# A change to a kernel

A Trainium2 kernel in Tile for eight cores. Each change is traced through the code before it is run; then its result is given, and at the end why.

## The inputs

From the reference program:

~~~python
kernel_name = 'mk_metaformer_d1_conv_nchw256_42d1e8'
~~~

The reference program's inputs, by name, type and shape, before any split over the cores:

~~~text
x: bfloat16 [4, 256, 64, 64]
L0_conv_wq: bfloat16 [64, 256]
L0_conv_bq: bfloat16 [64]
L0_conv_wk: bfloat16 [64, 256]
L0_conv_bk: bfloat16 [64]
L0_conv_wv: bfloat16 [256, 256]
L0_conv_bv: bfloat16 [256]
L0_ffn_attention_mask: bfloat16 [8, 1, 1, 4096]
L0_ffn_wr: bfloat16 [256, 1]
L0_ffn_br: bfloat16 [1]
L0_ffn_w1: bfloat16 [256, 1024]
L0_ffn_b1: bfloat16 [1024]
L0_ffn_w2: bfloat16 [1024, 256]
L0_ffn_b2: bfloat16 [256]
~~~

## The kernel

This version passes the check below.

~~~python
from contextlib import ExitStack
import concourse.bass as bass
from concourse import mybir
from concourse.masks import make_identity
from concourse.libnrt import PhysicalAddress, get_dma_mask_from_physical, logical_to_physical_core_id
F32 = mybir.dt.float32
BF = mybir.dt.bfloat16
ALU = mybir.AluOpType
ACTF = mybir.ActivationFunctionType
AX = mybir.AxisListType
GROUPS = [list(range(8))]
NROUND = 8
NWAY = 8
NT = NWAY - 1
N0 = 12
SAFE = (1e-30, 1e30)
KVW = 4 * 258 + 2 * 128
PE = mybir.EngineType.PE
DVE = mybir.EngineType.DVE
ACT = mybir.EngineType.Activation
POOL = mybir.EngineType.Pool
SP = mybir.EngineType.SP
def route(arm, rank):
    phys = logical_to_physical_core_id(arm.logical - arm.logical % 8 + rank, arm.node_id_4)
    pa = PhysicalAddress.from_phys(phys, node_id=arm.node_id_4)
    return dict(pid=pa.pnc, routing_id=pa.rid, dma_engine_mask=get_dma_mask_from_physical(int(arm) % 128, phys))
def arrivals(arm, senders):
    me = int(arm) % 128
    base = arm.logical - arm.logical % 8
    total = 0
    for r in senders:
        src = logical_to_physical_core_id(base + r, arm.node_id_4)
        total += bin(get_dma_mask_from_physical(src, me)).count("1")
    return total
def input_shard_spec():
    return {"x": (("core_a", "core_b"), None, None, None)}
def kernel(tc, ins, outs):
    nc = tc.nc
    with tc.manual_schedule(engines={PE, DVE, ACT, POOL}):
        ok = _kernel(tc, nc, ins, outs, False)
        with tc.If(ok == 0, preferred_fallthrough_block=True):
            _kernel(tc, nc, ins, outs, True)
def _kernel(tc, nc, ins, outs, guarded):
    x, out = ins["x"], outs[0]
    wq, bq = ins["L0_conv_wq"], ins["L0_conv_bq"]
    wk = ins["L0_conv_wk"]
    wv, bv = ins["L0_conv_wv"], ins["L0_conv_bv"]
    wr, br = ins["L0_ffn_wr"], ins["L0_ffn_br"]
    w1, b1 = ins["L0_ffn_w1"], ins["L0_ffn_b1"]
    w2, b2 = ins["L0_ffn_w2"], ins["L0_ffn_b2"]
    dq = nc.sync
    pid_s = dq.partition_id()
    pid_v = nc.vector.partition_id()
    half = pid_s % 2
    batch_v = pid_v // 2
    with ExitStack() as es:
        cp = es.enter_context(tc.sbuf_pool(name="const", bufs=1))
        wp = es.enter_context(tc.sbuf_pool(name="work", bufs=2))
        att = tc.sbuf_pool(name="att", bufs=1)
        at = att.__enter__()
        pre = tc.sbuf_pool(name="pre", bufs=1)
        pp = pre.__enter__()
        wvs = pp.tile([128, 2, 256], BF, name="wvs")
        nc.scalar.dma_start(out=wvs[:], in_=wv[:, :].rearrange("(t p) c -> p t c", p=128))
        wrv = pp.tile([128, 2], BF, name="wrv")
        wqk = pp.tile([128, 256], BF, name="wqk")
        nc.scalar.dma_start(out=wqk[0:64, :], in_=wk[:, :])
        nc.scalar.dma_start(out=wqk[64:128, :], in_=wq[:, :])
        nc.gpsimd.dma_start(out=wrv[:], in_=wr[:, 0].rearrange("(t p) -> p t", p=128), allow_slow_non_contiguous=True)
        wrb = cp.tile([128, 256], BF, name="wrb")
        nc.gpsimd.dma_start(out=wrb[:], in_=wr[:, 0].partition_broadcast(128))
        xs = pp.tile([128, 2, 2048], BF, name="xs")
        for g in range(4):
            dq.dma_start(
                out=xs[:, :, g * 512 : (g + 1) * 512].rearrange("p h (a b) -> p h a b", b=64),
                in_=x[0].rearrange("(h p) a b -> p h a b", p=128)[:, :, bass.ds(half * 32 + g * 8, 8), :],
            )
        bqd = cp.tile([128, 1], BF, name="bqd")
        dq.dma_start(out=bqd[0:64, :], in_=bq[:].unsqueeze(1))
        dq.dma_start(out=bqd[64:128, :], in_=bq[:].unsqueeze(1))
        bvb = cp.tile([128, 256], BF, name="bvb")
        dq.dma_start(out=bvb[:], in_=bv[:].partition_broadcast(128))
        brb = cp.tile([128, 1], BF, name="brb")
        dq.dma_start(out=brb[:], in_=br[:].partition_broadcast(128))
        xt = pp.tile([128, 16, 256], BF, name="xt")
        for h in range(2):
            dq.dma_start_transpose(xt[:, :, h * 128 : (h + 1) * 128], xs[:, h, :])
        w1s = cp.tile([128, 2, 1024], BF, name="w1s")
        dq.dma_start(out=w1s[:], in_=w1[:, :].rearrange("(t p) h -> p t h", p=128))
        w2s = cp.tile([128, 8, 256], BF, name="w2s")
        dq.dma_start(out=w2s[:], in_=w2[:, :].rearrange("(t p) d -> p t d", p=128))
        b1s = cp.tile([128, 8], BF, name="b1s")
        dq.dma_start(out=b1s[:], in_=b1[:].rearrange("(t p) -> p t", p=128), allow_slow_non_contiguous=True)
        b2s = cp.tile([128, 2], BF, name="b2s")
        dq.dma_start(out=b2s[:], in_=b2[:].rearrange("(t p) -> p t", p=128), allow_slow_non_contiguous=True)
        warm = cp.tile([128, 512], BF, name="warm")
        nc.vector.memset(warm[:], 0.0)
        warm2 = cp.tile([128, 1], BF, name="warm2")
        nc.scalar.activation(out=warm2[:], in_=warm[:, 0:1], func=ACTF.Exp)
        ident = cp.tile([128, 128], BF, name="ident")
        make_identity(nc, ident[:])
        ones = cp.tile([128, 128], BF, name="ones")
        nc.gpsimd.memset(ones[:], 1.0)
        nhalf = cp.tile([128, 8], F32, name="nhalf")
        nc.gpsimd.memset(nhalf[:], -0.5)
        kvo = [at.tile([128, KVW], BF, name=f"kvo{g}") for g in range(4)]
        kvr = [at.tile([128, KVW], BF, name=f"kvr{g}") for g in range(4)]
        for g in range(4):
            nc.gpsimd.memset(kvo[g][:, 0:1032].rearrange("p (a b) -> p a b", b=258)[:, :, 257:258], 1.0)
        def v_of(mt):
            t = (kvo if mt < 16 else kvr)[(mt % 16) // 4]
            return t[:, (mt % 4) * 258 : (mt % 4) * 258 + 258]
        def k_of(pair):
            t = (kvo if pair < 8 else kvr)[(pair % 8) // 2]
            return t[:, 1032 + (pair % 2) * 128 : 1032 + (pair % 2) * 128 + 128]
        qT = cp.tile([128, 2048], BF, name="qT")
        xT = at.tile([128, 16, 256], F32, name="xT")
        uT = cp.tile([128, 4, 2, 512], BF, name="uT")
        baseT = cp.tile([128, 4, 2, 512], BF, name="baseT")
        uu = cp.tile([128, 4, 2, 4, 128], BF, name="uu")
        bb = cp.tile([128, 4, 2, 4, 128], BF, name="bb")
        wmine = cp.tile([128, 17], F32, name="wmine")
        lrs = cp.tile([128, 16], F32, name="lrs")
        yT = cp.tile([128, 2, 2048], BF, name="yT")
        first = ExitStack()
        psy = first.enter_context(tc.psum_pool(name="ps_y", bufs=1, reuse_waits="tile"))
        psx = first.enter_context(tc.psum_pool(name="ps_x", bufs=1, reuse_waits="tile"))
        def pair_tile(shape, dt, name):
            return psx.tile(shape, dt, name=name, tag="pair", bufs=3)
        for i in range(9):
            pw = pair_tile([128, 512], F32, "pw")
            nc.tensor.matmul(pw[:], lhsT=warm[:, 0:128], rhs=warm[:], start=True, stop=True)
        wb = cp.tile([128, 2, 385], BF, name="wb")
        x2 = pp.tile([128, 2, 2048], BF, name="x2")
        rstd = pp.tile([128, 16], F32, name="rstd")
        turns = [0]
        pst = psy.tile([128, 16, 2], F32, name="pst", tag="pst")
        def square(g):
            sl = slice(g * 512, (g + 1) * 512)
            nc.vector.tensor_tensor(out=x2[:, 0, sl], in0=xs[:, 0, sl], in1=xs[:, 0, sl], op=ALU.mult)
        def sums(g):
            for j in range(4 * g, 4 * g + 4):
                sj = slice(j * 128, (j + 1) * 128)
                for k, src in enumerate([xs, x2]):
                    for h in range(2):
                        nc.tensor.matmul(
                            pst[:, j, k : k + 1], lhsT=src[:, h, sj], rhs=ones[:, 0:1],
                            start=(j == 0 and k == 0 and h == 0), stop=(k == 1 and h == 1), skip_group_check=True,
                        )
        def scales(a, b):
            sl = slice(a, b)
            t0 = wp.tile([128, b - a], F32, name=f"t0_{b - a}")
            nc.vector.tensor_copy(out=t0[:], in_=pst[:, sl, 0])
            yield
            t1 = wp.tile([128, b - a], F32, name=f"t1_{b - a}")
            nc.vector.tensor_tensor(out=t1[:], in0=t0[:], in1=t0[:], op=ALU.mult)
            yield
            t2 = wp.tile([128, b - a], F32, name=f"t2_{b - a}")
            nc.vector.scalar_tensor_tensor(
                out=t2[:], in0=pst[:, sl, 1], scalar=256.0, in1=t1[:], op0=ALU.mult, op1=ALU.subtract
            )
            yield
            nc.vector.tensor_scalar(out=t2[:], in0=t2[:], scalar1=0.0, scalar2=65536e-6, op0=ALU.max, op1=ALU.add)
            nc.gpsimd.tensor_tensor(out=rstd[:, sl], in0=t2[:], in1=nhalf[:, 0 : b - a], op=ALU.pow)
        for g in range(4):
            sl = slice(g * 512, (g + 1) * 512)
            nc.scalar.activation(out=x2[:, 1, sl], in_=xs[:, 1, sl], func=ACTF.Square)
            if g == 3:
                nc.scalar.activation(out=x2[:, 0, sl], in_=xs[:, 0, sl], func=ACTF.Square)
        rs = cp.tile([128, 3], F32, name="rs")
        wc = pp.tile([128, 3, 256], BF, name="wc")
        wsrc = [wqk[:], wvs[:, 0, :], wvs[:, 1, :]]
        wsum = cp.tile([128, 1], F32, name="wsum")
        wrh = pp.tile([128, 2], BF, name="wrh")
        for i in (1, 2, 0):
            nc.vector.reduce_sum(rs[:, i : i + 1], wsrc[i], axis=AX.X)
        nc.vector.reduce_sum(wsum[:], wrb[:], axis=AX.X)
        nc.vector.tensor_scalar(out=rs[:], in0=rs[:], scalar1=1.0 / 256, scalar2=None, op0=ALU.mult)
        nc.gpsimd.tensor_scalar(out=wsum[:], in0=wsum[:], scalar1=1.0 / 256, scalar2=None, op0=ALU.mult)
        nc.gpsimd.tensor_scalar(out=wrh[:], in0=wrv[:], scalar1=wsum[:], scalar2=None, op0=ALU.subtract)
        for i in (1, 2, 0):
            nc.vector.tensor_scalar(
                out=wc[:, i, :], in0=wsrc[i], scalar1=rs[:, i : i + 1], scalar2=256.0, op0=ALU.subtract, op1=ALU.mult
            )
        square(0)
        pts = []
        for h in range(2):
            pt = pair_tile([128, 384], BF, "pt") if h else psy.tile([128, 384], BF, name="pt", tag="pk")
            for i in (1, 2, 0):
                nc.tensor.transpose(pt[:, i * 128 : (i + 1) * 128], wc[:, i, h * 128 : (h + 1) * 128], ident[:])
            pts.append(pt)
        pvr = pair_tile([128, 2], F32, "pvr")
        for h in range(2):
            for i in range(2):
                nc.tensor.matmul(
                    pvr[:, h : h + 1], lhsT=wc[:, i + 1, h * 128 : (h + 1) * 128], rhs=wrh[:, i : i + 1],
                    start=(i == 0), stop=(i == 1),
                )
        sums(0)
        nc.vector.tensor_copy(out=wb[:, 0, 0:384], in_=pts[0][:])
        sc = scales(0, 4)
        next(sc)
        nc.vector.tensor_copy(out=wb[:, 1, 0:384], in_=pts[1][:])
        next(sc)
        nc.vector.tensor_copy(out=wb[:, :, 384], in_=pvr[:])
        next(sc)
        square(1)
        next(sc, None)
        square(2)
        def project(pr):
            ps = pair_tile([128, 2, 512], F32, "psx")
            for j in range(2):
                sl = slice((pr * 2 + j) * 128, (pr * 2 + j + 1) * 128)
                for h in range(2):
                    nc.tensor.matmul(
                        ps[:, j, 0:385], lhsT=xs[:, h, sl], rhs=wb[:, h, :], start=(h == 0), stop=(h == 1)
                    )
            return pr, ps
        def evict(pr, ps):
            r2 = rstd[:, pr * 2 : pr * 2 + 2]
            kk = wp.tile([128, 2, 64], BF, name="kk", bufs=6)
            nc.vector.tensor_tensor(
                out=kk[:], in0=ps[:, :, 0:64], in1=r2.unsqueeze(2).to_broadcast([128, 2, 64]), op=ALU.mult
            )
            qq = wp.tile([128, 2, 2, 64], BF, name="qq", bufs=6)
            nc.vector.tensor_tensor(
                out=qq[:], in0=ps[:, :, 64:128].unsqueeze(2).to_broadcast([128, 2, 2, 64]),
                in1=r2.unsqueeze(2).unsqueeze(3).to_broadcast([128, 2, 2, 64]), op=ALU.mult,
            )
            for j in range(2):
                mt = pr * 2 + j
                nc.scalar.activation(
                    out=v_of(mt)[:, 0:257], in_=ps[:, j, 128:385], func=ACTF.Copy, scale=rstd[:, mt : mt + 1]
                )
            return kk, qq
        def turn(kqs, pk=None):
            if pk is None:
                pk = psy.tile([128, 768], BF, name="pk", tag=["pk", "pst"][turns[0] % 2])
                turns[0] += 1
            for i, (kk, qq) in enumerate(kqs):
                nc.tensor.transpose(pk[:, i * 128 : (i + 1) * 128], kk[:].rearrange("p a b -> p (a b)"), ident[:])
                for j in range(2):
                    nc.tensor.transpose(
                        pk[:, 256 + (i * 2 + j) * 128 : 256 + (i * 2 + j + 1) * 128],
                        qq[:, j].rearrange("p a b -> p (a b)"), ident[:],
                    )
            return pk
        def unturn(g, pk):
            nc.vector.tensor_copy(out=kvo[g][:, 1032:1288], in_=pk[:, 0:256])
            nc.vector.tensor_scalar(
                out=qT[:, g * 512 : (g + 1) * 512], in0=pk[:, 256:768], scalar1=bqf[:], scalar2=None, op0=ALU.add
            )
        bqf = cp.tile([128, 1], F32, name="bqf")
        sums(1)
        pend = [project(0)]
        sc = scales(4, 8)
        next(sc)
        next(sc)
        nc.vector.tensor_copy(out=bqf[:], in_=bqd[:])
        next(sc)
        pend.append(project(1))
        kqs = [evict(*pend.pop(0))]
        next(sc, None)
        sums(2)
        sums(3)
        pend.append(project(2))
        kqs.append(evict(*pend.pop(0)))
        sc = scales(8, 16)
        next(sc)
        pks = [turn(kqs[0:2])]
        next(sc)
        next(sc)
        next(sc, None)
        pend.append(project(3))
        kqs.append(evict(*pend.pop(0)))
        unturn(0, pks[0])
        for p in range(4, 8):
            pend.append(project(p))
            kqs.append(evict(*pend.pop(0)))
            if p % 2 == 0:
                pk = turn(kqs[p - 2 : p])
            else:
                unturn(p // 2 - 1, pk)
        def scores(ch, b, s=None, pt=None, neg=None):
            if s is None:
                s = pss.tile([128, 4, 512], F32, name="s")
            sh = s if isinstance(s, list) else [s[:, 0:2, :], s[:, 2:4, :]]
            qs = slice(ch * 512, (ch + 1) * 512)
            for pr in range(2):
                for u in range(2):
                    nc.tensor.matmul(
                        sh[pr][:, u, :], lhsT=k_of(b * 2 + pr)[u * 64 : u * 64 + 64, :],
                        rhs=qT[u * 64 : u * 64 + 64, qs], start=True, stop=(neg is None), skip_group_check=True,
                    )
            if neg is not None:
                for j in range(4):
                    for nt in range(4):
                        nc.tensor.matmul(
                            s[:, j, nt * 128 : (nt + 1) * 128], lhsT=neg[:, nt : nt + 1].to_broadcast([128, 128]),
                            rhs=ident[:], start=False, stop=True, skip_group_check=True,
                        )
            if pt is None:
                pt = wp.tile([128, 4, 512], BF, name="pexp", bufs=3)
            for pr in range(2):
                nc.scalar.activation(
                    out=pt[:, pr * 2 : pr * 2 + 2, :], in_=sh[pr], func=ACTF.Exp
                )
            return ch, b, pt
        begun = None if guarded else scores(0, 0, [pair_tile([128, 2, 512], F32, "s0")[:] for _ in range(2)])
        kqs.append(evict(*pend.pop(0)))
        first.close()
        bank = es.enter_context(ExitStack())
        low = bank.enter_context(tc.psum_pool(name="ps_low", bufs=1, reuse_waits="tile"))
        def bank_tile(shape, dt, name, at):
            return low.tile(shape, dt, name=name, tag=f"b{at}")
        def later_constants():
            nc.gpsimd.iota(
                jj[:], pattern=[[1, NT]], base=1, channel_multiplier=0, allow_small_or_imprecise_dtypes=True
            )
            nc.vector.tensor_copy(out=brf[:], in_=brb[:])
            nc.vector.tensor_scalar(out=wrc[:], in0=wrb[:], scalar1=wsum[:], scalar2=None, op0=ALU.subtract)
            bnd = cp.tile([128, 1], F32, name="bnd")
            nc.vector.tensor_tensor_reduce(
                out=junk[:], in0=wrc[:], in1=wrc[:], scale=256.0, scalar=1e-30, op0=ALU.mult, op1=ALU.add,
                accum_out=bnd[:],
            )
            nc.gpsimd.tensor_tensor(out=bnd[:], in0=bnd[:], in1=nhalf[:, 0:1], op=ALU.pow)
            nc.vector.tensor_scalar(out=binv[:], in0=bnd[:], scalar1=1.0 / 2.02, scalar2=None, op0=ALU.mult)
            nc.vector.tensor_scalar(out=grid[:], in0=jj[:], scalar1=1.0 / NWAY, scalar2=None, op0=ALU.mult)
            nc.vector.memset(lo0[:], 0.0)
            for ti in range(16):
                nc.vector.tensor_tensor_reduce(
                    out=junk[:], in0=xT[:, ti, :], in1=wrc[:], scale=1.0, scalar=0.0, op0=ALU.mult, op1=ALU.add,
                    accum_out=xw[:, ti : ti + 1],
                )
        jj = cp.tile([128, NT], F32, name="jj")
        grid = cp.tile([128, NT], F32, name="grid")
        brf = cp.tile([128, 1], F32, name="brf")
        wrc = cp.tile([128, 256], F32, name="wrc")
        junk = cp.tile([128, 256], F32, name="junk")
        junka = cp.tile([128, 256], BF, name="junka")
        binv = cp.tile([128, 1], F32, name="binv")
        lo0 = cp.tile([128, 1], F32, name="lo0")
        xw = cp.tile([128, 16], F32, name="xw")
        every = cp.tile([128, 8, 17], F32, name="every")
        def exchange():
            with tc.collective(replica_groups=GROUPS, shared_outs=[every[:]], sems=1) as cc:
                (recv,) = cc.sems
                n = cc.remote_dma_broadcast_einops(every[:], wmine[:], remote_sem=recv, repeat="R p f -> S p R f")
                cc.wait_inc(recv, n, acquire=[every[:]])
        def post(ch, acc):
            last = ch == 3
            lr = lrs[:, ch * 4 : ch * 4 + 4]
            tt = cp.tile([128, 4, 256], F32, name="tt", bufs=2)
            mean = wp.tile([128, 4], F32, name="mean")
            rsd = wp.tile([128, 4], F32, name="rsd")
            dot = wp.tile([128, 4], F32, name="dot")
            s1 = wp.tile([128, 4], F32, name="s1")
            s2 = wp.tile([128, 4], F32, name="s2")
            ve = wp.tile([128, 4], F32, name="ve")
            sq = wp.tile([128, 4], F32, name="sq")
            sl = slice(ch * 4, ch * 4 + 4)
            def dots(nt):
                nc.vector.scalar_tensor_tensor(
                    out=dot[:, nt : nt + 1], in0=acc[nt][:, 256:257], scalar=lr[:, nt : nt + 1],
                    in1=xw[:, ch * 4 + nt : ch * 4 + nt + 1], op0=ALU.mult, op1=ALU.add,
                )
            def spread(a, b):
                nc.vector.scalar_tensor_tensor(
                    out=ve[:, a:b], in0=s2[:, a:b], scalar=256.0, in1=sq[:, a:b], op0=ALU.mult, op1=ALU.subtract
                )
                nc.vector.tensor_scalar(out=ve[:, a:b], in0=ve[:, a:b], scalar1=65536e-5, scalar2=None, op0=ALU.max)
                nc.gpsimd.tensor_tensor(out=rsd[:, a:b], in0=ve[:, a:b], in1=nhalf[:, 0 : b - a], op=ALU.pow)
            for nt in range(4):
                c = slice(nt, nt + 1)
                nc.vector.reciprocal(out=lr[:, c], in_=acc[nt][:, 257:258])
                if nt:
                    dots(nt - 1)
                nc.vector.scalar_tensor_tensor(
                    out=tt[:, nt, :], in0=acc[nt][:, 0:256], scalar=lr[:, c], in1=xT[:, ch * 4 + nt, :],
                    op0=ALU.mult, op1=ALU.add, accum_out=s1[:, c],
                )
                if last:
                    nc.scalar.activation(out=junka[:], in_=tt[:, nt, :], func=ACTF.Square, accum_out=s2[:, c])
            dots(3)
            if not last:
                for nt in range(4):
                    nc.vector.tensor_tensor_reduce(
                        out=junk[:], in0=tt[:, nt, :], in1=tt[:, nt, :], scale=1.0, scalar=0.0, op0=ALU.mult, op1=ALU.add,
                        accum_out=s2[:, nt : nt + 1],
                    )
            early = 2 if last else 0
            if last:
                p = slice(0, 2)
                nc.gpsimd.tensor_tensor(out=sq[:, p], in0=s1[:, p], in1=s1[:, p], op=ALU.mult)
                nc.gpsimd.tensor_scalar(
                    out=ve[:, p], in0=s2[:, p], scalar1=256.0, scalar2=65536e-5, op0=ALU.mult, op1=ALU.add
                )
                nc.gpsimd.tensor_tensor(out=ve[:, p], in0=ve[:, p], in1=sq[:, p], op=ALU.subtract)
                nc.gpsimd.tensor_scalar(out=ve[:, p], in0=ve[:, p], scalar1=65536e-5, scalar2=None, op0=ALU.max)
                nc.gpsimd.tensor_tensor(out=rsd[:, p], in0=ve[:, p], in1=nhalf[:, 0:2], op=ALU.pow)
            nc.vector.tensor_tensor(out=sq[:, early:4], in0=s1[:, early:4], in1=s1[:, early:4], op=ALU.mult)
            nc.vector.tensor_scalar(
                out=sq[:, early:4], in0=sq[:, early:4], scalar1=65536e-5, scalar2=None, op0=ALU.subtract
            )
            if last:
                spread(2, 4)
                safe = wp.tile([128, 16], F32, name="safe")
                nc.vector.tensor_scalar(out=safe[:], in0=lrs[:], scalar1=SAFE[0], scalar2=None, op0=ALU.is_gt)
                nc.vector.scalar_tensor_tensor(
                    out=safe[:], in0=lrs[:], scalar=SAFE[1], in1=safe[:], op0=ALU.is_lt, op1=ALU.mult,
                    accum_out=wmine[:, 16:17],
                )
            else:
                spread(0, 4)
            nc.vector.scalar_tensor_tensor(
                out=wmine[:, sl], in0=dot[:], scalar=256.0, in1=rsd[:], op0=ALU.mult, op1=ALU.mult
            )
            if last:
                exchange()
            def normalise():
                nc.vector.tensor_scalar(out=mean[:], in0=s1[:], scalar1=1.0 / 256, scalar2=None, op0=ALU.mult)
                nc.vector.tensor_scalar(out=rsd[:], in0=rsd[:], scalar1=256.0, scalar2=None, op0=ALU.mult)
                for nt in range(4):
                    nc.vector.tensor_scalar(
                        out=uu[:, ch, :, nt, :], in0=tt[:, nt, :].rearrange("p (h c) -> p h c", h=2), scalar1=mean[:, nt : nt + 1], scalar2=rsd[:, nt : nt + 1],
                        op0=ALU.subtract, op1=ALU.mult,
                    )
                    yield
                nc.gpsimd.tensor_tensor(
                    out=bb[:, ch].rearrange("p h n c -> p n h c"), in0=uu[:, ch].rearrange("p h n c -> p n h c"),
                    in1=tt[:].rearrange("p n (h c) -> p n h c", h=2), op=ALU.add,
                )
                for src, dst in ((uu, uT), (bb, baseT)):
                    if not last:
                        dq.dma_start_transpose(
                            dst[:, ch].rearrange("p h (n t) -> p (h n) t", t=128),
                            src[:, ch].rearrange("p h n c -> p (h n c)"),
                        )
            if last:
                return normalise()
            for _ in normalise():
                pass
        upper = tc.psum_pool(name="ps_s", bufs=1, reuse_waits="tile")
        pss = upper.__enter__()
        acc = None
        def av(ch, b, pt):
            nonlocal acc
            if b == 0:
                acc = [bank_tile([128, 512], F32, f"acc{i}", at=i) for i in range(4)]
            order = [(j, nt) for j in range(4) for nt in range(4)]
            if b in (0, 7):
                order.sort(key=lambda o: o[1])
            for j, nt in order:
                mt = b * 4 + j
                nc.tensor.matmul(
                    acc[nt][:, 0:258], lhsT=pt[:, j, nt * 128 : (nt + 1) * 128], rhs=v_of(mt),
                    start=(mt == 0), stop=(mt == 31), skip_group_check=True,
                )
                yield
        def row_max(ch):
            neg = wp.tile([128, 4], BF, name="neg")
            top = wp.tile([128, 2], F32, name="top")
            for nt in range(4):
                tok = slice(ch * 512 + nt * 128, ch * 512 + nt * 128 + 128)
                for side, kv in enumerate([kvo, kvr]):
                    s = pss.tile([128, 4, 512], F32, name="s")
                    for g in range(4):
                        for u in range(2):
                            nc.tensor.matmul(
                                s[:, 2 * u + g // 2, (g % 2) * 256 : (g % 2) * 256 + 256],
                                lhsT=qT[u * 64 : u * 64 + 64, tok],
                                rhs=kv[g][u * 64 : u * 64 + 64, 1032:1288], start=True, stop=True,
                            )
                    nc.vector.reduce_max(top[:, side : side + 1], s[:], axis=AX.XY)
                nc.vector.tensor_scalar(
                    out=neg[:, nt : nt + 1], in0=top[:, 0:1], scalar1=top[:, 1:2], scalar2=-1.0, op0=ALU.max, op1=ALU.mult,
                )
            return neg
        todo = [(ch, b) for ch in range(4) for b in range(8)]
        pend = begun
        unturn(3, turn(kqs[6:8], bank_tile([128, 768], BF, "pk", at=3)))
        with tc.collective(replica_groups=GROUPS, shared_outs=[t[:] for t in kvr], sems=4, stream="kv") as cc:
            for arm in tc.SwitchCoreId([POOL], n=128):
                rank = arm.logical % 8
                for g in range(4):
                    cc.remote_dma(kvr[g][:], kvo[g][:], remote_sem=cc.sems[g], **route(arm, rank ^ 1))
                for g in range(4):
                    cc.wait_inc(cc.sems[g], arrivals(arm, [rank ^ 1]), acquire=[kvr[g][:]])
        for g in range(4):
            nc.gpsimd.tensor_tensor(
                out=xT[:, 4 * g : 4 * g + 4, :], in0=xt[:, 4 * g : 4 * g + 4, :],
                in1=bvb[:].unsqueeze(1).to_broadcast([128, 4, 256]), op=ALU.add,
            )
        later_constants()
        pre.__exit__(None, None, None)
        ffp = None
        def flip(ch, src, dst, eng, spare=False):
            pu = bank_tile([128, 2, 512], BF, "pu", at=3) if spare else ffp.tile([128, 2, 512], BF, name="pu")
            for nt in range(4):
                for h in range(2):
                    nc.tensor.transpose(
                        pu[:, h, nt * 128 : (nt + 1) * 128], src[:, ch, h, nt, :], ident[:]
                    )
            if eng is nc.scalar:
                nc.scalar.copy(out=dst[:, ch], in_=pu[:])
            else:
                nc.vector.tensor_copy(out=dst[:, ch], in_=pu[:])
        if guarded:
            for ch in range(4):
                neg = row_max(ch)
                for b in range(8):
                    pend = scores(ch, b, neg=neg)
                    for _ in av(*pend) if (ch, b) != (3, 7) else ():
                        pass
                if ch < 3:
                    post(ch, acc)
        else:
            for nxt in todo[1:]:
                new = scores(*nxt)
                for _ in av(*pend):
                    pass
                if pend[1] == 7:
                    post(pend[0], acc)
                pend = new
        upper.__exit__(None, None, None)
        nc.scalar.activation(out=warm2[:], in_=warm[:, 0:1], func=ACTF.Gelu_apprx_tanh)
        upper = tc.psum_pool(name="ps_f", bufs=1, reuse_waits="tile")
        ffp = es.enter_context(upper)
        nc.vector.tensor_tensor(
            out=every[:, 0, 0:1], in0=uT[:, 2, 1, 511:512], in1=baseT[:, 2, 1, 511:512], op=ALU.add
        )
        for _ in av(*pend):
            pass
        tail = post(3, acc)
        att.__exit__(None, None, None)
        outv = out.rearrange("b (h p) y x -> b p h (y x)", p=128)
        gat = es.enter_context(tc.sbuf_pool(name="gat", bufs=1))
        alls = [gat.tile([128, 2, 8, 512], BF, name=f"all{ch}") for ch in range(4)]
        mw = cp.tile([128, 16], BF, name="mw")
        b2f = cp.tile([128, 2], F32, name="b2f")
        nc.gpsimd.tensor_copy(out=b2f[:], in_=b2s[:])
        gw = cp.tile([128, 2048], BF, name="gw")
        if True:
            def hidden(ch, hT, ht, a, b):
                ph = ffp.tile([128, 512], F32, name="ph", bufs=3)
                for h in range(2):
                    nc.tensor.matmul(
                        ph[:, a:b], lhsT=w1s[:, h, ht * 128 : (ht + 1) * 128], rhs=uT[:, ch, h, a:b],
                        start=(h == 0), stop=(h == 1),
                    )
                    if h == 1:
                        nc.scalar.activation(
                            out=hT[:, ht, a:b], in_=ph[:, a:b], func=ACTF.Gelu_apprx_tanh, bias=b1s[:, ht : ht + 1], scale=1.0
                        )
                    yield
            def back(py, hT, ht, dh, a, b):
                nc.tensor.matmul(
                    py[:, a:b], lhsT=w2s[:, ht, dh * 128 : (dh + 1) * 128], rhs=hT[:, ht, a:b],
                    start=(ht == 0), stop=(ht == 7),
                )
                yield
            def unload(ch, py, dh, a, b):
                nc.scalar.activation(
                    out=yT[:, dh, ch * 512 + a : ch * 512 + b], in_=py[:, a:b], func=ACTF.Identity,
                    bias=b2s[:, dh : dh + 1], scale=1.0,
                )
                return ch, dh, a, b
            def ffn():
                parts = [
                    (0, 0, 512, 0, 1), (1, 0, 512, 0, 1),
                    (2, 0, 256, 0, 1), (2, 256, 512, 2, 3), (3, 0, 256, 0, 1), (3, 256, 512, None, 2),
                ]
                items = [(p, ht) for p in range(6) for ht in range(8)]
                hTs, pys = {}, {}
                for i in range(len(items) + 2):
                    if i < len(items):
                        p, ht = items[i]
                        ch, a, b, _, _ = parts[p]
                        if ht == 0:
                            hTs[p] = wp.tile([128, 8, 512], BF, name="hT")
                        yield from hidden(ch, hTs[p], ht, a, b)
                        if (p, ht) == (3, 4):
                            flip(3, uu, uT, nc.vector)
                        if (p, ht) == (4, 2):
                            flip(3, bb, baseT, nc.vector)
                    if i < 2:
                        continue
                    p, ht = items[i - 2]
                    ch, a, b, *banks = parts[p]
                    if ht == 0:
                        pys[p] = [
                            ffp.tile([128, 512], F32, name="pu") if at is None else bank_tile([128, 512], F32, "py", at=at)
                            for at in banks
                        ]
                    for dh in range(1 if p else 2):
                        yield from back(pys[p][dh], hTs[p], ht, dh, a, b)
                    if ht == 7 and p == 0:
                        for dh in range(2):
                            yield unload(ch, pys[p][dh], dh, a, b)
                    elif ht == 7:
                        for dh in range(2):
                            py_of[pieces.index((ch, dh, a, b))] = pys[p][dh]
                            if dh:
                                for ht in range(8):
                                    yield from back(pys[p][dh], hTs[p], ht, dh, a, b)
                            yield ch, dh, a, b
            safe_all = cp.tile([128, 1], mybir.dt.int32, name="safe_all")
            def threshold():
                cnt1 = cp.tile([128, NT + 1], BF, name="cnt1")
                wq = cp.tile([128, NROUND, 32], F32, name="wq")
                nc.vector.tensor_scalar(
                    out=wq[:, 0, :].rearrange("p (a b) -> p a b", b=16), in0=every[:, bass.ds(batch_v * 2, 2), 0:16],
                    scalar1=binv[:], scalar2=0.5, op0=ALU.mult, op1=ALU.add,
                )
                wn = cp.tile([128, 16], F32, name="wn")
                wfull = cp.tile([128, 16], F32, name="wfull")
                lo = lo0
                for r in range(NROUND):
                    cm = wp.tile([128, NT, 32], BF, name="cm")
                    nc.vector.scalar_tensor_tensor(
                        out=cm[:], in0=wq[:, r, :].unsqueeze(1).to_broadcast([128, NT, 32]), scalar=lo[:],
                        in1=grid[:].unsqueeze(2).to_broadcast([128, NT, 32]), op0=ALU.subtract, op1=ALU.is_gt,
                    )
                    cnt = wp.tile([128, NT + 1], BF, name="cnt") if r != 1 else cnt1
                    with nc.allow_low_precision(reason="counts up to 32 are exact"):
                        nc.vector.reduce_sum(cnt[:, 0:NT], cm[:], axis=AX.X)
                        if r == 0:
                            nc.vector.reduce_sum(cnt1[:, NT : NT + 1], every[:, :, 16], axis=AX.X)
                    yield
                    lo16 = wp.tile([128, 1], F32, name="lo16")
                    nc.vector.tensor_scalar(out=lo16[:], in0=lo[:], scalar1=float(NWAY), scalar2=None, op0=ALU.mult)
                    if r + 1 < NROUND:
                        nc.vector.tensor_scalar(
                            out=wq[:, r + 1, :], in0=wq[:, r, :], scalar1=float(NWAY), scalar2=None, op0=ALU.mult
                        )
                    else:
                        nc.vector.tensor_scalar(
                            out=wn[:], in0=wmine[:, 0:16], scalar1=binv[:], scalar2=0.5, op0=ALU.mult, op1=ALU.add
                        )
                        nc.vector.tensor_scalar(
                            out=wfull[:], in0=wmine[:, 0:16], scalar1=brf[:], scalar2=None, op0=ALU.add
                        )
                        nc.vector.tensor_scalar(
                            out=wn[:], in0=wn[:], scalar1=float(NWAY) ** NROUND, scalar2=None, op0=ALU.mult
                        )
                    nw = NT + (r == 1)
                    pc = bank_tile([128, NT + 1], F32, "pc", at=2)
                    nc.tensor.matmul(pc[:, 0:nw], lhsT=ones[:], rhs=cnt[:, 0:nw], start=True, stop=True)
                    ind = wp.tile([128, NT], F32, name="ind")
                    lo2 = wp.tile([128, 1], F32, name="lo2")
                    nc.vector.tensor_scalar(
                        out=ind[:], in0=pc[:, 0:NT], scalar1=2046.5, scalar2=lo16[:], op0=ALU.is_gt, op1=ALU.add, accum_out=lo2[:]
                    )
                    if r == 1:
                        nc.vector.tensor_scalar(
                            out=safe_all[:], in0=pc[:, NT : NT + 1], scalar1=16383.5, scalar2=None, op0=ALU.is_gt
                        )
                    lo = lo2
                nc.vector.scalar_tensor_tensor(
                    out=mw[:], in0=wn[:], scalar=lo[:], in1=wfull[:], op0=ALU.is_gt, op1=ALU.mult
                )
            pgs = {}
            def gate(ch):
                pgs[ch] = pg = bank_tile([128, 512], F32, "pg", at=3 - ch % 2)
                for nt in range(4):
                    ti = ch * 4 + nt
                    nc.tensor.matmul(
                        pg[:, nt * 128 : (nt + 1) * 128], lhsT=mw[:, ti : ti + 1].to_broadcast([128, 128]), rhs=ident[:],
                        start=True, stop=True,
                    )
            def spread_gate(ch):
                gate(ch)
                if ch == 1:
                    nc.scalar.copy(out=gw[:, ch * 512 : (ch + 1) * 512], in_=pgs[ch][:])
                else:
                    nc.vector.tensor_copy(out=gw[:, ch * 512 : (ch + 1) * 512], in_=pgs[ch][:])
            py_of = {}
            def zed(k):
                ch, dh, a, b = pieces[k]
                cs = slice(ch * 512 + a, ch * 512 + b)
                z = alls[ch][:, dh, 0, a:b]
                if k in py_of:
                    nc.vector.scalar_tensor_tensor(
                        out=z, in0=py_of[k][:, a:b], scalar=b2f[:, dh : dh + 1], in1=gw[:, cs], op0=ALU.add, op1=ALU.mult
                    )
                else:
                    g = gw[:, cs] if ch else pgs[ch][:, a:b]
                    nc.vector.tensor_tensor(out=z, in0=yT[:, dh, cs], in1=g, op=ALU.mult)
                nc.vector.tensor_tensor(out=z, in0=z, in1=baseT[:, ch, dh, a:b], op=ALU.add)
            pieces = [
                (ch, dh, a, a + n)
                for ch, n in ((0, 256), (1, 512), (2, 256), (3, 256)) for a in range(0, 512, n) for dh in range(2)
            ]
            with tc.collective(replica_groups=GROUPS, shared_outs=[a[:] for a in alls], sems=len(pieces) + 1) as cc:
                def rest(arm, k):
                    ch, dh, a, b = pieces[k]
                    got = alls[ch][:, dh, 1:8, a:b]
                    cc.wait_inc(cc.sems[k], arrivals(arm, range(1, 8)), acquire=[got])
                    for half in range(2):
                        lo = 1 if half == 0 and ch < 2 else 0
                        tok = half * 2048 + ch * 512
                        dq.dma_start(
                            out=outv[lo:4, :, dh, tok + a : tok + b].rearrange("i p n -> p i n"),
                            in_=alls[ch][:, dh, 2 * lo + half : 8 : 2, a:b],
                        )
                def ship(k):
                    ch, dh, a, b = pieces[k]
                    mine = alls[ch][:, dh, 0, a:b]
                    for arm in tc.SwitchCoreId([POOL, SP], n=128):
                        rank = arm.logical % 8
                        if rank:
                            to = route(arm, 0)
                            cc.remote_dma(
                                alls[ch][:, dh, rank, a:b], mine, remote_sem=cc.sems[k], local_sem=cc.sems[-1], **to
                            )
                            if k + 1 == len(pieces):
                                cc.wait_inc(
                                    cc.sems[-1], len(pieces) * bin(to["dma_engine_mask"]).count("1"),
                                    acquire_for_writing=[t[:, :, 0] for t in alls], block_collective=True,
                                )
                            continue
                        if k == 0:
                            cc.wait_entry_barrier(synchronizes=[t[:] for t in alls])
                        if ch < 2:
                            dq.dma_start(out=outv[0, :, dh, ch * 512 + a : ch * 512 + b], in_=mine)
                        for i in [k] if k > 3 else [[], [], [], [0, 1, 2, 3]][k]:
                            rest(arm, i)
                th = threshold()
                fs = ffn()
                finished = []
                def run(gen, n):
                    for _ in range(n):
                        step = next(gen, 0)
                        if step:
                            finished.append(step)
                def until(k):
                    ch, dh, a, b = pieces[k]
                    while not any(f[:2] == (ch, dh) and f[2] <= a and b <= f[3] for f in finished):
                        run(fs, 1)
                def spare():
                    next(tail, None)
                for _ in range(2):
                    spare()
                run(fs, N0)
                for r in range(NROUND):
                    next(th)
                    spare()
                    run(fs, 6 if r < 3 else 5)
                next(th, None)
                until(3)
                run(fs, 2)
                gate(0)
                spread_gate(1)
                for k in range(4):
                    zed(k)
                    ship(k)
                until(5)
                for k in range(4, 6):
                    zed(k)
                    ship(k)
                spread_gate(2)
                spread_gate(3)
                for k in range(6, len(pieces)):
                    until(k)
                    zed(k)
                    ship(k)
            if not guarded:
                return nc.values_load(safe_all[0:1, 0:1], engines=[PE, DVE, ACT, POOL, SP], min_val=0, max_val=1)
~~~

## The check

Each version is built for the chip and then run in the instruction-level simulator with its race detector on. The run must end, and the outputs must be finite and agree with the reference within bounds. A version can fail by a data race, a semaphore race, a deadlock, NaN or inf, wrong values, a read of memory that it has not written, or a refusal by the build. The simulator fills memory that was never written with NaN and refuses most reads of bytes that still belong to an earlier tile. Tile gives a tile its slot at its first write; tiles of one tag take their slots in the order in which the code first writes them, while other ready work may be reordered; a deadlock over slots is found when the kernel is built.

## Change 1, to the kernel above

~~~diff
--- before.py
+++ after.py
@@ -12,6 +12,7 @@
 NROUND = 8
 NWAY = 8
 NT = NWAY - 1
+NPOOL = 2
 N0 = 12
 SAFE = (1e-30, 1e30)
 KVW = 4 * 258 + 2 * 128
@@ -496,7 +497,7 @@
         pre.__exit__(None, None, None)
         ffp = None
         def flip(ch, src, dst, eng, spare=False):
-            pu = bank_tile([128, 2, 512], BF, "pu", at=3) if spare else ffp.tile([128, 2, 512], BF, name="pu")
+            pu = bank_tile([128, 2, 512], BF, "pu", at=3) if spare else ffp.tile([128, 2, 512], BF, name="pu", tag="ph", bufs=4)
             for nt in range(4):
                 for h in range(2):
                     nc.tensor.transpose(
@@ -543,7 +544,7 @@
         gw = cp.tile([128, 2048], BF, name="gw")
         if True:
             def hidden(ch, hT, ht, a, b):
-                ph = ffp.tile([128, 512], F32, name="ph", bufs=3)
+                ph = ffp.tile([128, 512], F32, name="ph", bufs=4)
                 for h in range(2):
                     nc.tensor.matmul(
                         ph[:, a:b], lhsT=w1s[:, h, ht * 128 : (ht + 1) * 128], rhs=uT[:, ch, h, a:b],
@@ -569,11 +570,11 @@
             def ffn():
                 parts = [
                     (0, 0, 512, 0, 1), (1, 0, 512, 0, 1),
-                    (2, 0, 256, 0, 1), (2, 256, 512, 2, 3), (3, 0, 256, 0, 1), (3, 256, 512, None, 2),
+                    (2, 0, 256, 0, 1), (2, 256, 512, 2, 3), (3, 0, 256, 0, 1), (3, 256, 512, 2, 3),
                 ]
                 items = [(p, ht) for p in range(6) for ht in range(8)]
                 hTs, pys = {}, {}
-                for i in range(len(items) + 2):
+                for i in range(len(items) + 3):
                     if i < len(items):
                         p, ht = items[i]
                         ch, a, b, _, _ = parts[p]
@@ -584,13 +585,13 @@
                             flip(3, uu, uT, nc.vector)
                         if (p, ht) == (4, 2):
                             flip(3, bb, baseT, nc.vector)
-                    if i < 2:
+                    if i < 3:
                         continue
-                    p, ht = items[i - 2]
+                    p, ht = items[i - 3]
                     ch, a, b, *banks = parts[p]
                     if ht == 0:
                         pys[p] = [
-                            ffp.tile([128, 512], F32, name="pu") if at is None else bank_tile([128, 512], F32, "py", at=at)
+                            bank_tile([128, 512], F32, "py", at=at)
                             for at in banks
                         ]
                     for dh in range(1 if p else 2):
@@ -618,13 +619,15 @@
                 lo = lo0
                 for r in range(NROUND):
                     cm = wp.tile([128, NT, 32], BF, name="cm")
-                    nc.vector.scalar_tensor_tensor(
-                        out=cm[:], in0=wq[:, r, :].unsqueeze(1).to_broadcast([128, NT, 32]), scalar=lo[:],
-                        in1=grid[:].unsqueeze(2).to_broadcast([128, NT, 32]), op0=ALU.subtract, op1=ALU.is_gt,
-                    )
                     cnt = wp.tile([128, NT + 1], BF, name="cnt") if r != 1 else cnt1
                     with nc.allow_low_precision(reason="counts up to 32 are exact"):
-                        nc.vector.reduce_sum(cnt[:, 0:NT], cm[:], axis=AX.X)
+                        for i in range(NT):
+                            eng = nc.gpsimd if i < NPOOL else nc.vector
+                            eng.scalar_tensor_tensor(
+                                out=cm[:, i, :], in0=wq[:, r, :], scalar=lo[:],
+                                in1=grid[:, i : i + 1].to_broadcast([128, 32]), op0=ALU.subtract, op1=ALU.is_gt,
+                                accum_out=cnt[:, i : i + 1],
+                            )
                         if r == 0:
                             nc.vector.reduce_sum(cnt1[:, NT : NT + 1], every[:, :, 16], axis=AX.X)
                     yield
@@ -746,7 +749,7 @@
                 for r in range(NROUND):
                     next(th)
                     spare()
-                    run(fs, 6 if r < 3 else 5)
+                    run(fs, 5 if r < 3 else 4)
                 next(th, None)
                 until(3)
                 run(fs, 2)
~~~

### Trace

1. Hunks in order.
 - `NPOOL = 2`: a new constant.
 - `flip`: its `pu` moves to tag "ph" of `ffp`, `bufs=4`.
 - `hidden`: `ph` goes from 3 to 4 slots.
 - `parts`: the last part's banks go from `None, 2` to `2, 3`.
 - `range(len(items) + 3)`, `i < 3`, `items[i - 3]`: the lag of `back` behind `hidden` goes from 2 to 3.
 - `py`: the `ffp` "pu" branch goes.
 - `threshold`: one wide compare and a `reduce_sum` become seven `scalar_tensor_tensor` with `accum_out`, two on GpSimd and five on VectorE. Buffers: `cm`, `cnt`, `cnt1`, `wq`, `lo`, `grid`.
 - `run(fs, ...)`: 6/5 becomes 5/4.

2. PSUM space. `ps_low` holds tags b0 to b3, four banks. `ph` is 512 fp32 = 2048 bytes, one bank; four slots make four. The `flip` tile is 2 x 512 bf16 = 2048 bytes and sits in the same tag, whose hidden tile carries the name and the variable `ph`. Total: 4 + 4 = 8 banks. Previously 4 + 3 + 1 = 8. No "pu" tag remains in `ffp`; the `spare` branch of `flip` is not taken by either call. The space fits exactly.

3. Lag, by hand. i = 0, 1, 2 run only `hidden`: 6 yields. At i = 3 item 0 reaches `back`, two yields for part 0. i = 3..10 give 8 x 4 = 32, so 38, and the two `unload` yields make 40. From i = 11 part 1 costs 3 per trip. The loop ends at i = 50, where `items[47]` is part 5, ht 7. All 48 items get their `back`; nothing indexes past the list, and `until(13)` finds its last yield.

4. Yields issued before the gates: 12 + 3 x 5 + 5 x 4 = 47, then `until(3)` is already satisfied (40), then `run(fs, 2)` gives 49, the end of i = 13. Part 1 is in progress on b0 and b1. `pc` at b2 is finished. Is `yT` for chunk 0 written before `zed(0)`? Yes, both `unload` calls lie at yields 39 and 40.

5. Could a bank's next tile be written in code order before the last read of the previous one? Tag by tag.
 - b3: `pg0` is read by `zed(0..3)`; then `pg2` by its copy in `spread_gate(2)`; then part 3 dh 1, read by `zed(9)`; then part 5 dh 1.
 - b2: eight `pc`, then `pg1`, `pg3`, part 3 dh 0 (read by `zed(8)`), part 5 dh 0.
 - b0/b1: part 0, part 1 (read by `zed(4)`, `zed(5)`), part 2, part 4.
 Part 3 finishes at i = 34, and `until(8)`/`until(9)` are followed at once by `zed(8)`, `zed(9)`. Part 5 first writes b2 at i = 43. Part 4 first writes at i = 35, after `zed(6)`, `zed(7)` at i = 26. Every old reader precedes the new writer in code, so no slot cycle appears.

6. Does reading one bank while the other is written collide? `zed(12)` reads b2 on VectorE while TensorE writes dh 1 in b3. The Trainium skill's page on PSUM raises a collision for one bank and quadrant only; the banks differ here, and a tile's release orders reuse.

7. `flip` among the `ph` slots. The first flip comes at part 3, ht 4 (i = 28), the second at part 4, ht 2 (i = 34). Each takes a slot after a `ph` that ScalarE's Gelu frees, and its own slot is freed by the VectorE copy emitted directly behind its transposes. VectorE's earlier work there is `zed(7)` or `zed(9)`, whose matmuls are earlier on TensorE. All dependencies run backwards in program order. `uT` of chunk 3 is written at i = 28 and first read at i = 32; `baseT` is written at i = 34 and read by `zed(10)` after i = 42. The source `uu` needs four `spare()` steps and `bb` the fifth; ten are made before.

8. `hT` has two slots. Part p+2 starts at i = 8p + 16, part p's last `back` is at i = 8p + 10. The longer lag leaves a gap of six.

9. The threshold's arithmetic. Old: `cm[i] = (wq - lo) > grid[i]`, then a sum over 32. New, per i: the same operands, `in1=grid[:, i : i + 1].to_broadcast([128, 32])`, and `accum_out=cnt[:, i : i + 1]`. Does the accumulator sum the output, whatever op1 is? The existing `safe` line uses op1 mult with `accum_out=wmine[:, 16:17]`, and the test `16383.5` requires 16 per partition, 16 x 128 x 8 = 16384. So it is a sum. Counts up to 32 are exact in bf16.

10. Initialisation of `cnt`. Round 0 writes columns 0..6 of `cnt` and `cnt1[:, 7]`; round 1 writes `cnt1[:, 0:7]`, and its matmul takes `nw` = 8 columns. Other rounds take 7. Every read column is written. `cm` is no longer read at all, which leaves only writes and a slot release.

11. Sharing across engines. GpSimd writes columns 0 and 1 (bytes 0 to 3), VectorE columns 2 to 6. The bytes are disjoint, and Tile's access tracking makes the matmul wait for both. `lo` and `wq` come from VectorE, so GpSimd waits on it; the next round's `cm` and `cnt` are in rotating slots. Two successive GpSimd instructions write separate columns, and neither reads the other's output, so the Trainium skill's warning about consecutive Pool instructions does not bite. Could Pool hang on something earlier? `exchange()` and the bb add precede it in code, and `ship` follows the threshold. No backward wait arises.

12. Legality of the new Pool operands. All of `wq`, `lo`, `grid`, `cm`, `cnt` are SBUF tiles starting at partition 0; none is PSUM, so the GPSIMD ban does not apply. The bf16 accumulator lies inside `allow_low_precision`. The remaining question is whether Pool takes `scalar_tensor_tensor` with `accum_out`: the passing code uses `tensor_tensor` and `tensor_scalar` there, never an accumulator. The Trainium skill does not say. No printed line shows a refusal, but the doubt stays open.

13. Weighing. Bank reuse, lag, slot order, yield counts and initialisation all close. The riskiest new access is the pair of GpSimd compares with `accum_out=cnt[:, i : i + 1]`; its data side closes by the disjoint columns and the tracked `pc` matmul. Should anything fail, a build refusal of that form would come first. The forecast is a pass with that reservation.

Verdict before the run: it passes the check (chance of passing: 57 in 100).

### Result

The version was refused by the build.

~~~text
ValueError: I-2536: Engine Pool is invalid for TensorScalarPtr instruction. Must be DVE. A scalar_tensor_tensor runs only on the Vector engine (DVE), and the compiler refuses the program. Use nc.vector.scalar_tensor_tensor
~~~

## Trying a fix

I-2536 refuses a `scalar_tensor_tensor` on Pool; it runs only on DVE. Step 12 left this form as a doubt, but the message faults the instruction itself, not its accumulator. The line `eng = nc.gpsimd if i < NPOOL else nc.vector` sends columns 0 and 1 to GpSimd. A repair that keeps them on GpSimd needs another Pool form of `(wq - lo) > grid[i]`. `tensor_scalar` gives it, with `lo` and `grid[:, i : i + 1]` as per-partition scalars. Its `accum_out` cannot count here: the `ind` line needs `8 * lo` added once to seven tests, so `op1` reduces and `scalar2` seeds. VectorE therefore sums Pool's two rows of `cm`. No other printed `scalar_tensor_tensor` is on GpSimd.

~~~diff
--- before.py
+++ after.py
@@ -623,6 +623,11 @@
                     with nc.allow_low_precision(reason="counts up to 32 are exact"):
                         for i in range(NT):
-                            eng = nc.gpsimd if i < NPOOL else nc.vector
-                            eng.scalar_tensor_tensor(
+                            if i < NPOOL:
+                                nc.gpsimd.tensor_scalar(
+                                    out=cm[:, i, :], in0=wq[:, r, :], scalar1=lo[:], scalar2=grid[:, i : i + 1],
+                                    op0=ALU.subtract, op1=ALU.is_gt,
+                                )
+                                continue
+                            nc.vector.scalar_tensor_tensor(
                                 out=cm[:, i, :], in0=wq[:, r, :], scalar=lo[:],
                                 in1=grid[:, i : i + 1].to_broadcast([128, 32]), op0=ALU.subtract, op1=ALU.is_gt,
@@ -631,4 +636,5 @@
                         if r == 0:
                             nc.vector.reduce_sum(cnt1[:, NT : NT + 1], every[:, :, 16], axis=AX.X)
+                        nc.vector.reduce_sum(cnt[:, 0:NPOOL], cm[:, 0:NPOOL, :], axis=AX.X)
                     yield
                     lo16 = wp.tile([128, 1], F32, name="lo16")
~~~

Pool now runs only `tensor_scalar` in the threshold, and all seven counts are written by VectorE before the matmul reads them. The compare keeps its operands and order, and the sum waits for Pool's rows of `cm`. New risks are `is_gt` or two pointer scalars on Pool. The refused build could also hide a fault in the bf16 accumulator of the five VectorE compares or in the bank changes. Banks still total eight, so a pass is more likely than not. Chance of passing: 73 in 100.

The patched version passed the check.

The run confirms that the build takes `is_gt` with two pointer scalars on Pool, and that the results stay within the check's bounds; the patched version was not run on a chip. The patch cures the fault. It gives up counting on Pool: GpSimd keeps its two compares a round, but VectorE adds a `reduce_sum` that waits for them. The bank and lag hunks passed along with it, none tested alone.

## Why change 1 failed

The message supplies the deciding rule: `scalar_tensor_tensor` belongs to the Vector engine alone. Before the change the compare was issued as `nc.vector.scalar_tensor_tensor(`, so the rule was kept. With `NPOOL = 2` the variable `eng` put two such instructions on GpSimd in each of the eight rounds, sixteen in one call of `_kernel`. The form is barred whatever its operands are.

On a chip. The build refuses this version, so no program exists and nothing reaches a chip.

The trace in hindsight. Step 12 went wrong. It listed memories and start partitions, then wrote "No printed line shows a refusal, but the doubt stays open", and step 13 forecast a pass. The doubt was also aimed at the wrong half: "Pool takes `scalar_tensor_tensor` with `accum_out`", as if the accumulator were the question, when the opcode itself is barred from Pool.

The printed code hinted at this. Every `scalar_tensor_tensor` in the passing kernel is on `nc.vector`. In `post`, `spread` uses one such instruction on VectorE, while the early half forms the same variance term on Pool from a `tensor_scalar`, whose extra `65536e-5` is taken off `sq` in the other half, and a `tensor_tensor` subtract. That is a hint, not a proof.

Step 3 says part 1 costs "3 per trip"; that holds only until its ht 7 trip, which yields more. The yield count of 49 in step 4 recounts correctly. Step 4 puts part 1 on b0 and b1 at that point, but with `range(1 if p else 2)` its dh 1 first writes b1 in the ht 7 trip, at i = 18.

Step 7 names `zed(9)` as VectorE work before the second flip. With the lag of 3 that flip is emitted at i = 34 ahead of part 3's last `back`, so `zed(8)` and `zed(9)` follow it. Step 11 says the bb add precedes the threshold in code; chunk 3's bb add is made by the fifth `spare()`, after the compares of round 2.

None of these slips bears on the refusal. The conclusions on banks, lag and slots agree with the patched version, which keeps those hunks and passes. Step 10's remark that `cm` is no longer read does not carry over to it: there VectorE sums the first two rows of `cm`.

To carry over. When a change moves an instruction from VectorE to GpSimd, check that Pool accepts that very instruction before checking its operands: `scalar_tensor_tensor` is Vector-only here, although `tensor_tensor` and `tensor_scalar` run on Pool in the same kernel.
